# A change to a kernel

A Trainium2 kernel in raw Bass. Each change is traced through the code before it is run; then its result is given, and at the end why.

## The inputs

From the reference program:

~~~python
kernel_name = 'mk_adaln_d1_jaxref_r4_e992a8'
~~~

The reference program's inputs, by name, type and shape:

~~~text
L0_attn_x: float32 [2, 2048, 256]
L0_attn_Wq: float32 [256, 256]
L0_attn_bq: float32 [256]
L0_attn_Wk: float32 [256, 256]
L0_attn_bk: float32 [256]
L0_attn_Wv: float32 [256, 256]
L0_attn_bv: float32 [256]
L0_attn_Wo: float32 [256, 256]
L0_attn_bo: float32 [256]
L0_ffn_norm_gamma: float32 [256]
L0_ffn_slot_norm_gamma: float32 [256]
L0_ffn_slot_embeds: float32 [8, 128, 256]
L0_ffn_w1: float32 [8, 256, 1024]
L0_ffn_b1: float32 [8, 1024]
L0_ffn_w2: float32 [8, 1024, 256]
L0_ffn_b2: float32 [8, 256]
L0_c: float32 [2, 256]
L0_wmod: float32 [256, 1536]
~~~

## The kernel

This version passes the check below. Parts that the changes do not touch are left out, as marked.

~~~python
from contextlib import ExitStack
import concourse.bass as bass
from concourse import mybir
F32 = mybir.dt.float32
BF16 = mybir.dt.bfloat16
FP16 = mybir.dt.float16
I32 = mybir.dt.int32
U32 = mybir.dt.uint32
ALU = mybir.AluOpType
ACT = mybir.ActivationFunctionType
AX = mybir.AxisListType
P = 128
LN_EPS = 1e-5
GATE_MIN = 0.25
NORM_MIN = 1e-12
class Count:
    def __init__(self, base=0):
        self.base, self.n = base, 0
    def next(self):
        self.n += 1
        return self.base + self.n
class Area:
    def __init__(self, whole, start=0):
        self.whole, self.at = whole, start
# ... lines 25 to 37 left out
def row0(ap, i):
    names = "xyz"[:len(ap.shape) - 2]
    inner = " ".join(names)
    return ap[bass.ds(i, 1)].rearrange(f"o p {inner} -> (o p) {inner}")
def row(ap, i):
    names = "xyz"[:len(ap.shape) - 2]
    inner = " ".join(names)
    return ap[:, bass.ds(i, 1)].rearrange(f"p o {inner} -> p (o {names[0]}) {' '.join(names[1:])}")
def adaln_block(nc, x, Wq, bq, Wk, bk, Wv, bv, Wo, bo, gamma, slot_gamma, slot_embeds,
                w1, b1, w2, b2, c, wmod, out):
    B, L, D = x.shape
    E, S, _ = slot_embeds.shape
    HID = w1.shape[2]
    H = 16
    DH = D // H
    U = int(0.6 * 512)
    M = E * S
    NT = L // P
    DC = D // P
    HC = HID // P
    SCALE = 1.0 / DH ** 0.5
    RMS = D ** 0.5
    HALF = L // 2
    G = 4
    GW = G * P
    NG = NT // G
# ... lines 64 to 66 left out
    PAIRS = H // 2
# ... lines 68 to 76 left out
    opens = lambda u: u == 0 or UNITS[u - 1][0] < UNITS[u][0]
    LAST_FIRST_HALF = max(u for u in range(NU) if UNITS[u][2] == 0)
# ... lines 79 to 84 stand in the diff
    k_parts = [nc.dram_tensor(f"k_parts{b}", [3, D, KW], BF16).ap() for b in range(B)]
    heads_out = [nc.dram_tensor(f"heads_out{b}", [L * H, DH], F32).ap() for b in range(B)]
    mod_dram = nc.dram_tensor("mod_rows", [B, 6 * D], F32).ap()
    with ExitStack() as ctx:
        def sb(name, shape, dt=F32):
            return ctx.enter_context(nc.sbuf_tensor(name, shape, dt))
        def sem(name):
            return ctx.enter_context(nc.semaphore(name))
        PS = ctx.enter_context(nc.psum_tensor("psum", [P, 8, 512], F32))
        X = sb("x_res", [P, B, NT, D])
        Wqs, Wks, Wvs, Wos = (sb(n, [P, DC, D]) for n in ("Wq_sb", "Wk_sb", "Wv_sb", "Wo_sb"))
        WoG = sb("Wo_gated", [P, DC, D])
        boG = sb("bo_gated", [P, D])
        bqc, bkc = sb("bq_col", [P, DC]), sb("bk_col", [P, DC])
        bqB, bvB, boB = (sb(n, [P, D]) for n in ("bq_row", "bv_row", "bo_row"))
        gamB = sb("gamma_row", [P, D])
        modC = sb("mod_cols", [P, 2, DC, B])
        modR = sb("mod_rows_sb", [P, B, 4, D])
        SNT = sb("slots_T", [P, DC, M])
        b1s = sb("b1_cols", [P, E, HC])
        identF = sb("identF", [P, P])
# ... lines 106 to 113 left out
        stat6 = sb("stat6", [P, NT, 6])
        mv = sb("mean_var", [P, NT, 2])
        rs_v, rs_y, rs_a = sb("rs_v", [P, NT]), sb("rs_y", [P, NT]), sb("rs_a", [P, NT])
        rstd = sb("rstd", [P, NT])
        rms = sb("rms", [P, NT])
        ss = sb("sumsq", [P, NT])
# ... lines 120 to 124 left out
        XN = XN1[:, :, 0:D]
# ... lines 126 to 197 left out
        W1 = a.take([DC, HID])
        W2 = a.take([HC, D])
        B2 = a.take([D])
# ... lines 201 to 203 left out
        CM = a.take([M])
        AO = a.take([4, D])
        AT = a.take([2, D])
        sq = a.take([D])
# ... lines 208 to 213 left out
        Y = a.take([2, D])
# ... lines 215 to 218 left out
        nrm, z2, rz2 = (sb(n, [P, NT]) for n in ("nrm", "z2", "rz2"))
# ... lines 220 to 223 left out
        vstep, pstep = sem("vector_step"), sem("pool_step")
        consts_ready, sil_ready, mod_ready, mod_done = sem("consts_ready"), sem("sil_ready"), sem("mod_ready"), sem("mod_done")
        sn_ready, snT_ready, snT_done, setup_done = sem("sn_ready"), sem("snT_ready"), sem("snT_done"), sem("setup_done")
        var_ready, sqrt_done = sem("var_ready"), sem("sqrt_done")
# ... lines 228 to 236 left out
        wog_ready, ln1_ready = sem("wo_gated_ready"), sem("ln1_ready")
# ... lines 238 to 248 left out
        os_ready, oT_ready, oT_used, on_ready = sem("os_ready"), sem("oT_ready"), sem("oT_used"), sem("on_ready")
        pads_ready = sem("pads_ready")
# ... lines 251 to 256 stand in the diff
        w1_in, w2_in = sem("w1_in"), sem("w2_in")
        cmax_done, cmT_ready, diag_ready, mxb_ready, mxr_ready = (
# ... lines 259 to 262 left out
        e2_ready, e2x_ready, e2T_ready, y_ready, y_done = sem("e2_ready"), sem("e2x_ready"), sem("e2T_ready"), sem("y_ready"), sem("y_done")
# ... lines 264 to 268 left out
        heads_rows = [h.rearrange("(t p h) d -> t p (h d)", p=P, h=H) for h in heads_out]
        @block.sync
        def _(sp):
# ... lines 272 to 312 left out
            def head_to_sbuf(b, i, par):
                h0 = i * (2 * DH) + par * DH
                sp.wait_ge(base_ready, b * (H * NT) + i * 32 + (par + 1) * NT)
                at = 0
# ... lines 317 to 319 left out
                at = 0
# ... lines 321 to 334 left out
            def queries_to_sbuf(b, g):
                col = (g // 2) * GW + (g % 2) * HALF
                if g == 3:
                    sp.wait_ge(qnT_ready, b * NT + G)
                for cc in range(DC):
                    sp.dma_start(QG[:, g % 3, cc], q_parts[b][:, cc * P:(cc + 1) * P, col:col + GW].rearrange("r p n -> p r n")).then_inc(qg_in[g % 3], 16)
            def attention_keys(b):
                sp.wait_ge(pads_ready, 3 * (b + 1))
                with sp.Fori(0, PAIRS) as i:
                    for par in range(2):
                        h0 = i * (2 * DH) + par * DH
                        sp.wait_ge(k2_used, b * H + i * 2 + (par + 1))
                        at = 0
# ... lines 348 to 360 stand in the diff
                    sp.wait_ge(scattered[k], B * PAIRS * CH * 16)
# ... lines 362 to 374 stand in the diff
                        sp.wait_ge(y_done, b * NT + i * 2 + (par + 3))
                        sp.dma_start(row0(out_v[b], i * 2 + par), Y[:, par]).then_inc(y_out[par], 16)
# ... lines 377 to 380 left out
            for g in range(3):
                queries_to_sbuf(0, g)
            for u in range(NU):
                parts_to_dram(1, u)
                if u == share(G + 1)[-1]:
                    queries_to_sbuf(0, 3)
# ... lines 387 to 401 stand in the diff
                sp.wait_ge(y_out[par], B * (NT // 2) * 16)
            sp.wait_ge(zero_out, 64)
        @block.gpsimd
        def _(pool):
            g = nc.gpsimd
            ps = Count()
# ... lines 408 to 416 left out
            pool.wait_ge(pstep, ps.next())
# ... lines 418 to 427 left out
            def hdiff(b, i):
# ... lines 429 to 431 left out
                for cc in range(DC):
                    g.tensor_tensor(HD[:, cc].rearrange("p (a n) -> p a n", a=2), hT(2 * i + 1, cc), hT(2 * i, cc), ALU.subtract).then_inc(hd_ready, 1)
            def third_part(b, u):
                pool.wait_ge(part2_ready, b * NU + u + 1)
                g.tensor_tensor(SPL[:, u % SLOTS, 2], R1[:, u % 3], SPL[:, u % SLOTS, 1], ALU.subtract).then_inc(parts_ready, 1)
                if u % 10 == 0:
                    hdiff(b, u // 10)
            def normalised(b, k):
                pool.wait_ge(xT_ready, b * 8 + (k - 1) * 2)
                for j in range(G):
                    t = (k // 2) * G + (k % 2) * (NT // 2) + j
                    last = g.tensor_scalar(XH[:, k % 2, j], X[:, b, t], mv[:, t, 0:1], rstd[:, t:t + 1], ALU.subtract, ALU.mult)
                last.then_inc(xhat_ready, 1)
            def value_bias(b, t):
# ... lines 446 to 451 stand in the diff
                NMv = NM[:].rearrange("p t h r -> p (t h) r")
                g.tensor_copy(NMv[:, :, 0], nm).then_inc(pstep, 1)
                pool.wait_ge(pstep, ps.next())
                g.tensor_tensor(nmr, nm, NMv[:, :, 0], ALU.subtract).then_inc(pstep, 1)
                pool.wait_ge(pstep, ps.next())
                g.tensor_copy(NMv[:, :, 1], nmr).then_inc(pstep, 1)
                pool.wait_ge(pstep, ps.next())
                g.tensor_tensor(NMv[:, :, 2], nmr, NMv[:, :, 1], ALU.subtract).then_inc(nm_ready, 1)
# ... lines 460 to 525 left out
                    normalised(1, 3)
# ... lines 527 to 532 stand in the diff
            pads(1)
# ... lines 534 to 537 left out
        def _(act):
# ... lines 539 to 544 left out
            last.then_inc(ss_ready, 1)
            act.wait_ge(var_ready, 1)
            s.activation(rs_y[:], rs_v[:], ACT.Sqrt).then_inc(sqrt_done, 1)
# ... lines 548 to 584 left out
            def attend(b):
                def take_queries(i, par, n):
                    act.wait_ge(gathered, b * H + i * 2 + (n + 3))
                    s.activation(QS[0:TERMS + 5, par, 0:U], PS[0:TERMS + 5, 4, 0:U], ACT.Identity).then_inc(qs_ready, 1)
                def exps(i, par, gs):
                    for k in gs:
# ... lines 591 to 593 left out
                        slot = k % 4
                        s.activation(PX[:, slot, :, 0:U], PS[:, 2 * (k % 2):2 * (k % 2) + 2, 0:U], ACT.Exp, scale=SCALE).then_inc(p_ready, 1)
                take_queries(0, 0, 0)
                def act_head(i, par, more):
                    exps(i, par, range(0, 7))
                    if more:
                        take_queries(i, 1 - par, par + 1)
# ... lines 601 to 620 stand in the diff
                def turned(i, par, n):
                    act.wait_ge(xsT_ready, b * NT + i * 2 + (n + 1))
                    s.activation(XT[:, par], PS[:, par, 0:D].rearrange("p (c n) -> p c n", c=DC), ACT.Identity).then_inc(xt_ready, 1)
                def keep_logits(i, par):
                    act.wait_ge(lg_ready, b * NT + i * 2 + (par + 1))
                    s.activation(row(LS, i * 2 + par), PS[:, 2 + 2 * par:4 + 2 * par].rearrange("p a n -> p (a n)"), ACT.Identity).then_inc(lg_copied, 1)
# ... lines 627 to 634 left out
                for k in range(2):
                    act.wait_ge(mxb_ready, 2 * b + k + 1)
                    s.activation(MXR[:, k * 512:(k + 1) * 512], PS[:, 6 + k], ACT.Identity).then_inc(mxr_ready, 1)
# ... lines 638 to 641 left out
                    s.activation(E1[:, NT // 2:NT], E1[:, NT // 2:NT], ACT.Exp).then_inc(e1_ready, 1)
# ... lines 643 to 652 stand in the diff
                    s.activation(E2[:, par], LS[:, t] if isinstance(t, int) else row(LS, t), ACT.Exp, bias=nrm[:, bass.ds(t, 1)],
                                 accum_out=z2[:, bass.ds(t, 1)]).then_inc(e2_ready, 1)
                def combine_turned(i, par):
                    act.wait_ge(e2x_ready, b * NT + i * 2 + (par + 1))
                    act.wait_ge(y_ready, b * NT + i * 2 + (par + 1))
# ... lines 658 to 669 stand in the diff
            act.wait_ge(mod_in, 16 * 6)
# ... lines 671 to 684 left out
            maxima(1)
# ... lines 686 to 695 stand in the diff
            v = nc.vector
            vs = Count()
            def refine(n, out_, mult):
                a_, y_, v_ = rs_a[:, 0:n], rs_y[:, 0:n], rs_v[:, 0:n]
                v.reciprocal(a_, y_).then_inc(vstep, 1)
                dve.wait_ge(vstep, vs.next())
                v.tensor_tensor(a_, a_, v_, ALU.mult).then_inc(vstep, 1)
                dve.wait_ge(vstep, vs.next())
                v.tensor_tensor(a_, a_, y_, ALU.add).then_inc(vstep, 1)
                dve.wait_ge(vstep, vs.next())
                v.reciprocal(a_, a_).then_inc(vstep, 1)
                dve.wait_ge(vstep, vs.next())
                v.tensor_scalar(out_, a_, 2.0 * mult, None, ALU.mult).then_inc(vstep, 1)
                dve.wait_ge(vstep, vs.next())
            dve.wait_ge(sil_ready, 1)
            v.tensor_scalar(ce, ce, 1.0, None, ALU.add).then_inc(vstep, 1)
# ... lines 712 to 819 left out
            def maxima(b):
                def row_maximum(i, par, t):
# ... lines 822 to 825 left out
                    v.tensor_tensor_reduce(SC[:, t % 4], PS[:, 4 + 2 * (t % 2):6 + 2 * (t % 2)].rearrange("p a n -> p (a n)"), SC[:, t % 4], 1.0, -3.0e38,
                                           ALU.add, ALU.max, SMX[:, i * 2 + par, t:t + 1]).then_inc(max_done, 1)
# ... lines 828 to 833 stand in the diff
                v.tensor_scalar(negmax[:].rearrange("p t h -> p h t"), SMX, -1.0, None, ALU.mult)
                v.tensor_tensor(spars[:].rearrange("p t h -> p h t"), SMX, SMN, ALU.subtract).then_inc(vstep, 1)
                dve.wait_ge(vstep, vs.next())
# ... lines 837 to 844 left out
                dve.wait_ge(vstep, vs.next())
                spTf = spT.rearrange("p k n -> p (k n)")
                for q in range(ROUNDS):
                    for k in range(3):
                        last = v.tensor_scalar(cmpo[:, k], spTf, cand.bitcast(F32)[:, k:k + 1], 0.0, ALU.is_ge, ALU.add, accum_out=cnt[:, k:k + 1])
# ... lines 850 to 855 stand in the diff
                    v.tensor_reduce(picked, pick, AX.X, ALU.max).then_inc(vstep, 1)
                    v.tensor_scalar(steps, steps, 2, None, ALU.logical_shift_right).then_inc(vstep, 1)
                    vs.next()
                    dve.wait_ge(vstep, vs.next())
                    v.tensor_tensor(found, found, picked, ALU.bitwise_xor).then_inc(vstep, 1)
                    dve.wait_ge(vstep, vs.next())
                    v.tensor_tensor(cand, steps, found.to_broadcast([P, 3]), ALU.bitwise_xor).then_inc(vstep, 1)
                    dve.wait_ge(vstep, vs.next())
                thr = found.bitcast(F32)[:, 0:1]
                v.tensor_scalar(masks[:, 0], spT, thr, None, ALU.is_gt)
                v.tensor_scalar(masks[:, 1], spT, thr, None, ALU.is_equal).then_inc(masks_ready, 1)
# ... lines 867 to 872 stand in the diff
                v.tensor_copy(totS, PS[:, 7, H:2 * H]).then_inc(vstep, 1)
                dve.wait_ge(vstep, vs.next())
                th = lambda ap: ap.rearrange("p (t h) -> p t h", h=H)
                v.tensor_tensor(th(rA), th(PS[:, 6, NT * H:2 * NT * H]), totS.rearrange("p (o h) -> p o h", o=1).to_broadcast([P, NT, H]), ALU.add)
                v.tensor_tensor(rB, PS[:, 6, 0:NT * H], MK[:, 0], ALU.mult).then_inc(vstep, 1)
                dve.wait_ge(vstep, vs.next())
                v.tensor_tensor(rA, rA, MK[:, 1], ALU.mult).then_inc(vstep, 1)
                dve.wait_ge(vstep, vs.next())
                v.tensor_tensor(rA, rA, rB, ALU.add).then_inc(vstep, 1)
                dve.wait_ge(vstep, vs.next())
                v.tensor_tensor(rB, MK[:, 0], MK[:, 1], ALU.add).then_inc(vstep, 1)
                dve.wait_ge(vstep, vs.next())
                v.tensor_scalar(rB, rB, -float(2 * L), float(2 * L), ALU.mult, ALU.add).then_inc(vstep, 1)
                dve.wait_ge(vstep, vs.next())
                v.tensor_tensor(rank[:].rearrange("p t h -> p (t h)"), rA, rB, ALU.add).then_inc(rank_ready, 1)
                dve.wait_ge(rank_ready, b + 1)
            def attend(b):
# ... lines 890 to 896 left out
                def build(i, par, n):
# ... lines 898 to 902 left out
                    v.tensor_copy(SK[:, par, :, TERMS:TERMS + 3], NM[:, :, bass.ds(h, 1)].rearrange("p t o r -> p t (o r)")).then_inc(sk_ready, 1)
                def indices(i, par, n):
                    dve.wait_ge(idx_ready, b * H + i * 2 + (n + 1))
                    dve.wait_ge(scattered[par], b * (PAIRS * CH * 16) + (i * (CH * 16) + (n // 2) * CH * 16))
                    v.tensor_scalar(IDX[:, par], PS[:, 7, CH * P:CH * P + CH], hcol[:, bass.ds(i * 2 + n, 1)], None, ALU.add).then_inc(idx_used, 1)
# ... lines 908 to 910 left out
                def finish(i, par, n):
                    dve.wait_ge(oT_ready, b * H + i * 2 + (n + 1))
# ... lines 913 to 919 stand in the diff
                        build(i, par, par + 2)
                        onehot(i, par, par + 2)
                    if not first:
                        finish(i, 1 - par, par - 1)
                    indices(i, par, par)
                    take_out(i, par)
# ... lines 926 to 930 left out
                for par in range(2):
# ... lines 932 to 985 stand in the diff
                    t = i * 2 + n
                    v.scalar_tensor_tensor(out=XS[:, par], in0=XN[:, t] if isinstance(t, int) else row(XN, t), scalar=rms[:, bass.ds(t, 1)], in1=gamB[:],
                                           op0=ALU.mult, op1=ALU.mult).then_inc(xs_ready, 1)
                def maxima(i, par):
                    t = i * 2 + par
                    tile = LS[:, t] if isinstance(t, int) else row(LS, t)
                    dve.wait_ge(lg_copied, b * NT + i * 2 + (par + 3))
                    dve.wait_ge(cmax_done, b * (NT + 1) + i * 2 + (par + 1))
                    v.tensor_tensor(CM, CM, tile, ALU.max).then_inc(cmax_done, 1)
# ... lines 995 to 1031 left out
                def hidden(e):
                    dve.wait_ge(h_ready, b * E + e + 1)
                    dve.wait_ge(eo_ready, b * E + e)
                    v.tensor_tensor(HBs, PS[:, 2:4].rearrange("p a (j n) -> p (a j) n", n=P),
                                    b1s[:, bass.ds(e, 1)].rearrange("p o j -> p (o j)").rearrange("p (j o) -> p j o", o=1).to_broadcast([P, HC, P]),
                                    ALU.add).then_inc(hb_ready, 1)
# ... lines 1038 to 1045 left out
                n0 = vs.base + vs.n
                dve.wait_ge(mxr_ready, 2 * b + 1)
                dve.wait_ge(zero_out, 64)
# ... lines 1049 to 1070 stand in the diff
                    if UNITS[u][0] < NG - 1:
                        normalised(UNITS[u][0] + 1)
# ... lines 1073 to 1078 left out
            v.memset(rs_a[:], 0.0).then_inc(ln1_ready, 2)
            maxima(0)
            select(0)
# ... lines 1082 to 1091 stand in the diff
            mm, tr = nc.tensor.matmul, nc.tensor.transpose
            pe.sem_inc(k2_used, 2)
            pe.sem_inc(gathered, 2)
            pe.sem_inc(p_used, 2)
            pe.sem_inc(aoT_ready, 4)
# ... lines 1097 to 1100 left out
            pe.sem_inc(at_ready, 2)
            pe.sem_inc(x1_done, 2)
            pe.sem_inc(lg_copied, 2)
            pe.sem_inc(y_ready, 2)
            pe.sem_inc(y_done, 2)
# ... lines 1106 to 1168 left out
            def maxima(b):
# ... lines 1170 to 1198 left out
                with pe.Fori(0, PAIRS - 1) as i:
                    for par in range(2):
# ... lines 1201 to 1206 stand in the diff
                for k in range(2):
                    last = tr(PS[:, 6, k * P:(k + 1) * P], spf[:, k * P:(k + 1) * P], identF[:])
# ... lines 1209 to 1211 left out
                for q in range(ROUNDS):
                    pe.wait_ge(cnt_ready, b * ROUNDS + q + 1)
                    mm(PS[:, 7, 0:3], same_head[:], cnt[:, 0:3], start=True, stop=True).then_inc(tot_ready, 1)
                    natural(b, q)
                    if b == 0:
                        for u in share(q):
# ... lines 1218 to 1224 stand in the diff
                last.then_inc(mkT_ready, 1)
                pe.wait_ge(mk_ready, b + 1)
                for k in range(1, NT):
                    w = (NT - k) * H
                    mm(PS[:, 6].rearrange("p (g n) -> p g n", g=2)[:, :, k * H:NT * H], onesB[:], MK[:, :, 0:w], start=(k == 1), stop=False, skip_group_check=True)
                mm(PS[:, 6], below[:], MK.rearrange("p g n -> p (g n)"), start=False, stop=True, skip_group_check=True)
# ... lines 1231 to 1234 left out
            def attend(b):
# ... lines 1236 to 1303 left out
                pe_head(PAIRS - 1, 0, False, 1)
                pe_head(PAIRS - 1, 1, False, 0)
                turn(PAIRS - 1, 1)
# ... lines 1307 to 1331 stand in the diff
                    for cc in range(DC):
                        last = tr(PS[:, par, cc * P:(cc + 1) * P], XS[:, par, cc * P:(cc + 1) * P], identF[:])
# ... lines 1334 to 1372 left out
                def hidden(e):
# ... lines 1374 to 1378 left out
                    pe.wait_ge(w1_in, b * (E * 16) + e * 16 + 16)
                    pe.wait_ge(hb_ready, b * E + e)
                    pe.wait_ge(slt_ready, b * E + e + 1)
                    for j in range(HC):
                        for cc in range(DC):
                            last = mm(PS[:, 2 + j // 4, (j % 4) * P:(j % 4 + 1) * P], W1[:, cc, j * P:(j + 1) * P], SLT[:, cc], start=(cc == 0), stop=(cc == DC - 1))
                    last.then_inc(h_ready, 1)
# ... lines 1386 to 1396 stand in the diff
                    for e in range(E):
                        last = tr(PS[:, 2 * par + e // 4, (e % 4) * P:(e % 4 + 1) * P], E2[:, par, e * P:(e + 1) * P], identF[:])
                    last.then_inc(e2x_ready, 1)
                def mix(i, par):
                    pe.wait_ge(e2T_ready, b * NT + i * 2 + (par + 1))
                    pe.wait_ge(y_done, b * NT + i * 2 + (par + 1))
                    for e in range(E):
                        last = mm(PS[:, 4 + par, 0:D], E2T[:, par, e], EO[:, e], start=(e == 0), stop=(e == E - 1))
                    last.then_inc(y_ready, 1)
# ... lines 1406 to 1426 left out
            pe.wait_ge(resid_ready, B * NU)
            pe.wait_ge(kbarp_ready, B)
            pe.wait_ge(qn_ready, NT)
            attend(0)
            maxima(1)
# ... lines 1432 to 1442 stand in the diff
        'L0_ffn_w1', 'L0_ffn_b1', 'L0_ffn_w2', 'L0_ffn_b2', 'L0_c', 'L0_wmod']
_OUTS = [((2, 2048, 256), 'float32')]
# ... lines 1445 to 1461 left out
~~~

## The check

Each version is built for the chip and then run in the instruction-level simulator with its race detector on. The run must end, and the outputs must be finite and agree with the reference within bounds. A version can fail by a data race, a semaphore race, a deadlock, NaN or inf, wrong values, a read of memory that it has not written, or a refusal by the build. The simulator fills memory that was never written with NaN and refuses most reads of bytes that still belong to an earlier tile.

## Change 1, to the kernel above

~~~diff
--- before.py
+++ after.py
@@ -79,6 +79,7 @@
     K2 = K1 + HALF
     KW = K2 + HALF
     share = lambda q: range(q * NU // ROUNDS, (q + 1) * NU // ROUNDS)
+    tiles_of_head = lambda h: () if h < 2 else (h - 2,) if h < H - 2 else (NT - 4 + 2 * (h % 2), NT - 3 + 2 * (h % 2))
     token_tile = lambda t: (t // G // 2) * G + (t // G % 2) * (NT // 2) + t % G
     assert (B, L, D, S, HID, NT * H) == (2, 2048, 256, P, 1024, 256) and UP % 2 == 0
     q_parts = [nc.dram_tensor(f"q_parts{b}", [3, D, L], BF16).ap() for b in range(B)]
@@ -251,6 +252,7 @@
         scattered = [sem(f"scattered{i}") for i in range(2)]
         ao_in = [sem(f"ao_in{i}") for i in range(4)]
         aoT_ready, at_ready, wo_ready, x1_done = sem("aoT_ready"), sem("at_ready"), sem("wo_ready"), sem("x1_done")
+        boG_ready, x_biased = sem("bo_gated_ready"), sem("x_biased")
         xh2_ready, h2_ready, ss_ready = sem("xh2_ready"), sem("h2_ready"), sem("ss_ready")
         xs_ready, xsT_ready, xt_ready, lg_ready, xn_ready = sem("xs_ready"), sem("xsT_ready"), sem("xt_ready"), sem("lg_ready"), sem("xn_ready")
         lg_copied = sem("lg_copied")
@@ -348,13 +350,15 @@
                         for n in (3, 2, 1):
                             sp.dma_start(K2S[par][at:at + n * DH, :], k_parts[b][0:n, bass.ds(h0, DH), K1:KW]).then_inc(k2_in[par], 16)
                             at += n * DH
-            def heads_to_sbuf(b, n0, n1):
+            def head_rows(b, t):
+                n = (4, 2)[b]
+                sp.wait_ge(aoT_ready, b * NT + t + 5 - n)
+                sp.dma_start(AO[:, t % n], heads_rows[b][t]).then_inc(ao_in[t % n], 16)
+            def first_rows(b):
                 for k in range(2):
                     sp.wait_ge(scattered[k], (b + 1) * PAIRS * CH * 16)
-                with sp.Fori(n0, n1) as i:
-                    for j in range(4):
-                        sp.wait_ge(aoT_ready, b * NT + i * 4 + (j + 1))
-                        sp.dma_start(AO[:, j], row0(heads_rows[b], i * 4 + j)).then_inc(ao_in[j], 16)
+                for t in range((4, 2)[b]):
+                    head_rows(b, t)
             def weights(b):
                 sp.wait_ge(oT_used, B * H)
                 for k in range(2):
@@ -362,13 +366,16 @@
                 if b:
                     for par in range(2):
                         sp.wait_ge(y_out[par], b * (NT // 2) * 16)
-                with sp.Fori(0, E) as e:
+                for e in range(E):
                     sp.wait_ge(h_ready, b * E + e)
-                    sp.dma_start(W1, row0(w1.rearrange("e (c p) n -> e p c n", p=P), e)).then_inc(w1_in, 16)
+                    sp.dma_start(W1, w1[e].rearrange("(c p) n -> p c n", p=P)).then_inc(w1_in, 16)
                     sp.wait_ge(eo_ready, b * E + e)
-                    sp.dma_start(W2, row0(w2.rearrange("e (j p) n -> e p j n", p=P), e)).then_inc(w2_in, 16)
+                    sp.dma_start(W2, w2[e].rearrange("(j p) n -> p j n", p=P)).then_inc(w2_in, 16)
+                    if b == 0 and e < E - 1:
+                        for par in range(2):
+                            head_rows(1, 2 * e + 2 + par)
                     sp.wait_ge(eo_done, b * E + e)
-                    sp.dma_start(B2, b2[bass.ds(e, 1), :].to_broadcast([P, D])).then_inc(w2_in, 16)
+                    sp.dma_start(B2, b2[e:e + 1, :].to_broadcast([P, D])).then_inc(w2_in, 16)
             def results(b):
                 with sp.Fori(0, NT // 2) as i:
                     for par in range(2):
@@ -387,15 +394,17 @@
             attention_keys(0)
             first_heads(1)
             other_heads(1)
-            for g in range(NG):
+            for g in range(3):
                 queries_to_sbuf(1, g)
             sp.wait_ge(base_ready, 2 * NT + B * H * NT)
-            heads_to_sbuf(0, 0, NT // 4)
+            first_rows(0)
+            queries_to_sbuf(1, 3)
+            for t in range(4, NT):
+                head_rows(0, t)
             attention_keys(1)
-            heads_to_sbuf(1, 0, 1)
+            first_rows(1)
             weights(0)
             results(0)
-            heads_to_sbuf(1, 1, NT // 4)
             weights(1)
             results(1)
             for par in range(2):
@@ -446,6 +455,11 @@
                 tt = token_tile(t)
                 pool.wait_ge(v_copied, b * NT + t + 1)
                 g.tensor_tensor(V[:, tt, :, 0:DH], V[:, tt, :, 0:DH], bvB[:].rearrange("p (h d) -> p h d", h=H), ALU.add).then_inc(v_done, 1)
+            def output_bias(b):
+                gated = (boB, boG)[b]
+                g.tensor_tensor(gated[:], boB[:], modR[:, b, 0], ALU.mult).then_inc(boG_ready, 1)
+                pool.wait_ge(boG_ready, B - b)
+                g.tensor_tensor(X[:, b], X[:, b], gated[:].rearrange("p (o d) -> p o d", o=1).to_broadcast([P, NT, D]), ALU.add).then_inc(x_biased, 1)
             def shifts(b):
                 pool.wait_ge(sp_ready, b + 1)
                 nm = negmax[:].rearrange("p t h -> p (t h)")
@@ -527,6 +541,8 @@
             pool.wait_ge(qk_ready, B * NU)
             pads(0)
             attend(0)
+            for b in reversed(range(B)):
+                output_bias(b)
             shifts(1)
             for t in range(NT):
                 value_bias(1, t)
@@ -601,20 +617,25 @@
                     exps(i, par, range(7, 8))
                 for h in range(H):
                     act_head(h // 2, h % 2, h < H - 1)
-            def project_heads(b):
-                act.wait_ge(oT_used, H * (b + 1))
-                with act.Fori(0, NT // 2) as i:
-                    for par in range(2):
-                        act.wait_ge(aoT_ready, b * NT + i * 2 + (par + 5))
-                        s.activation(AT[:, par], PS[:, par, 0:D], ACT.Identity).then_inc(at_ready, 1)
-                act.wait_ge(var_ready, 4 + 2 * b)
+                    if b == 1:
+                        if h == 1:
+                            root(4)
+                        for t in tiles_of_head(h - 1):
+                            square(0, t)
+                if b == 1:
+                    for t in tiles_of_head(H - 1):
+                        square(0, t)
+                    root(5)
+            def take_heads(b, t, i=0):
+                act.wait_ge(aoT_ready, b * NT + i * 2 + (t + 5))
+                s.activation(AT[:, t % 2], (PS[:, 2], PS[:, 5])[b][:, t % 2 * D:(t % 2 + 1) * D], ACT.Identity).then_inc(at_ready, 1)
+            def root(n):
+                act.wait_ge(var_ready, n)
                 s.activation(rs_y[:], rs_v[:], ACT.Sqrt).then_inc(sqrt_done, 1)
-                with act.Fori(0, NT) as t:
-                    act.wait_ge(h2_ready, b * NT + t + 1)
-                    act.wait_ge(ss_ready, b * NT + t + 1)
-                    s.activation(sq, row(XN, t), ACT.Square, accum_out=ss[:, bass.ds(t, 1)]).then_inc(ss_ready, 1)
-                act.wait_ge(var_ready, 5 + 2 * b)
-                s.activation(rs_y[:], rs_v[:], ACT.Sqrt).then_inc(sqrt_done, 1)
+            def square(b, t):
+                act.wait_ge(h2_ready, b * NT + t + 1)
+                act.wait_ge(ss_ready, b * NT + t + 1)
+                s.activation(sq, XN[:, t], ACT.Square, accum_out=ss[:, t:t + 1]).then_inc(ss_ready, 1)
             def experts(b):
                 for k in range(2):
                     act.wait_ge(scattered[k], B * PAIRS * CH * 16)
@@ -643,10 +664,16 @@
                 def gelu(e):
                     act.wait_ge(hb_ready, b * E + e + 1)
                     s.activation(HBs, HBs, ACT.Gelu).then_inc(hg_ready, 1)
+                def rows_turned(e):
+                    if b == 0:
+                        for par in range(2):
+                            take_heads(1, par, e)
                 dispatch(0, 0)
                 with act.Fori(0, E - 1) as e:
                     dispatch(e, 1)
+                    rows_turned(e)
                     gelu(e)
+                rows_turned(E - 1)
                 gelu(E - 1)
                 def combine_exp(i, par, n):
                     t = i * 2 + n
@@ -658,12 +685,23 @@
                     s.activation(E2T[:, par].rearrange("p e n -> p (e n)"), PS[:, 2 * par:2 * par + 2].rearrange("p a n -> p (a n)"), ACT.Identity).then_inc(e2T_ready, 1)
                 act.wait_ge(eo_ready, (b + 1) * E)
                 act.wait_ge(eo_done, (b + 1) * E)
+                if b == 0:
+                    root(6)
                 combine_exp(0, 0, 0)
                 combine_exp(0, 1, 1)
-                with act.Fori(0, NT // 2 - 1) as i:
-                    for par in range(2):
-                        combine_turned(i, par)
-                        combine_exp(i, par, par + 2)
+                if b == 0:
+                    for t in range(NT - 2):
+                        combine_turned(t // 2, t % 2)
+                        combine_exp(t // 2, t % 2, t % 2 + 2)
+                        for k in range(2 * t, min(2 * t + 2, NT)):
+                            square(1, k)
+                        if t == NT // 2:
+                            root(7)
+                else:
+                    with act.Fori(0, NT // 2 - 1) as i:
+                        for par in range(2):
+                            combine_turned(i, par)
+                            combine_exp(i, par, par + 2)
                 for par in range(2):
                     combine_turned(NT // 2 - 1, par)
             deviations(0)
@@ -686,10 +724,9 @@
             for q in range(ROUNDS):
                 take_natural(1, q)
                 take_values(1, q)
-            project_heads(0)
+                take_heads(0, q)
             attend(1)
             experts(0)
-            project_heads(1)
             experts(1)
         @block.vector
         def _(dve):
@@ -828,6 +865,40 @@
                 for h in range(H):
                     for t in range(NT):
                         row_maximum(h // 2, h % 2, t)
+            def add_heads(b, t, i=0):
+                xt = X[:, b, t] if isinstance(i, int) else row(X[:, b], i * 2 + t)
+                at = stat6[:, t] if isinstance(i, int) else row(stat6[:], i * 2 + t)
+                if isinstance(i, int) and t == 0:
+                    dve.wait_ge(x_biased, B)
+                dve.wait_ge(wo_ready, b * NT + i * 2 + (t + 1))
+                v.tensor_tensor(xt, xt, PS[:, ((4, 6), (6, 7))[b][t % 2], 0:D], ALU.add).then_inc(x1_done, 1)
+                dve.wait_ge(x1_done, b * NT + i * 2 + (t + 3))
+                v.bn_stats(at, xt)
+            def spread(b):
+                v.memset(rs_a[:], 0.0).then_inc(vstep, 1)
+                dve.wait_ge(vstep, vs.next())
+                for t in range(NT):
+                    last = v.bn_aggr(mv[:, t], stat6[:, t])
+                last.then_inc(vstep, 1)
+                dve.wait_ge(vstep, vs.next())
+                v.tensor_scalar(rs_v[:], mv[:, :, 1], LN_EPS, None, ALU.add).then_inc(var_ready, 1)
+            def spread_roots(b):
+                dve.wait_ge(sqrt_done, 4 + 2 * b)
+                refine(NT, rstd[:], 1.0)
+            def second_norm(b, tiles):
+                for t in tiles:
+                    v.scalar_tensor_tensor(out=XN[:, t], in0=X[:, b, t], scalar=mv[:, t, 0:1], in1=modR[:, b, 2],
+                                           op0=ALU.subtract, op1=ALU.mult).then_inc(xh2_ready, 1)
+                for t in tiles:
+                    dve.wait_ge(xh2_ready, b * NT + t + 1)
+                    v.scalar_tensor_tensor(out=XN[:, t], in0=XN[:, t], scalar=rstd[:, t:t + 1], in1=modR[:, b, 1],
+                                           op0=ALU.mult, op1=ALU.add).then_inc(h2_ready, 1)
+            def row_norms(b):
+                v.memset(CM, -3.0e38).then_inc(cmax_done, 1)
+                dve.wait_ge(ss_ready, 1 + NT * (b + 1))
+                v.tensor_scalar(rs_v[:], ss[:], NORM_MIN * NORM_MIN, None, ALU.max).then_inc(var_ready, 1)
+                dve.wait_ge(sqrt_done, 5 + 2 * b)
+                refine(NT, rms[:], RMS)
             def select(b):
                 dve.wait_ge(relu_done, (b + 1) * (H * 17) + 2)
                 dve.wait_ge(max_done, (b + 1) * (H * NT) + 4)
@@ -850,6 +921,8 @@
                     last.then_inc(cnt_ready, 1)
                     if b == 0 and q:
                         split_units(1, share(q - 1))
+                    if b == 1 and q > 1:
+                        add_heads(0, q - 2)
                     dve.wait_ge(tot_ready, b * ROUNDS + q + 1)
                     v.scalar_tensor_tensor(out=pick, in0=PS[:, 7, 0:3], scalar=U - 0.5, in1=steps, op0=ALU.is_ge, op1=ALU.mult).then_inc(vstep, 1)
                     dve.wait_ge(vstep, vs.next())
@@ -867,6 +940,9 @@
                 if b == 0:
                     split_units(1, share(ROUNDS - 1))
                     second_part(1, NU - 1)
+                else:
+                    for t in range(NT - 2, NT):
+                        add_heads(0, t)
                 dve.wait_ge(mkT_ready, b + 1)
                 v.tensor_copy(MK.rearrange("p g n -> p (g n)"), PS[:, 6].bitcast(BF16)[:, 0:4 * P]).then_inc(mk_ready, 1)
                 dve.wait_ge(prefix_ready, b + 1)
@@ -913,7 +989,7 @@
                     v.tensor_reduce(OR, PS[:, 7, 0:CH * P].rearrange("p (j g d) -> p j d g", g=4, d=32)[:, :, 0:DH + 1], AX.X, ALU.add).then_inc(oT_used, 1)
                     dve.wait_ge(oT_used, b * H + i * 2 + (n + 1))
                     v.reciprocal(ORr, OR[:, :, DH]).then_inc(vstep, 1)
-                    dve.wait_ge(vstep, i * 2 + (vs.base + vs.n + n + 1))
+                    dve.wait_ge(vstep, vs.next() if b else i * 2 + (vs.base + vs.n + n + 1))
                     v.tensor_tensor(ON[:, par], OR[:, :, 0:DH], ORr.rearrange("p (j o) -> p j o", o=1).to_broadcast([P, CH, DH]), ALU.mult).then_inc(on_ready, 1)
                 def dve_head(i, par, first, last):
                     if not last:
@@ -932,54 +1008,26 @@
                     build(0, par, par)
                     onehot(0, par, par)
                 for cc in range(DC):
-                    v.tensor_tensor(WoG[:, cc], Wos[:, cc], modR[:, b, 0], ALU.mult)
-                v.tensor_tensor(boG[:], boB[:], modR[:, b, 0], ALU.mult).then_inc(wog_ready, 1)
-                dve_head(0, 0, True, False)
-                dve_head(0, 1, False, False)
-                with dve.Fori(1, PAIRS - 1) as i:
-                    for par in range(2):
-                        dve_head(i, par, False, False)
-                dve_head(PAIRS - 1, 0, False, True)
-                dve_head(PAIRS - 1, 1, False, True)
-                finish(PAIRS - 1, 1, 1)
-                vs = Count(vs.base + vs.n + H)
-            def project_heads(b):
-                nonlocal vs
-                n0 = vs.base + vs.n
-                with dve.Fori(0, NT // 2) as i:
-                    for par in range(2):
-                        xt = row(X[:, b], i * 2 + par)
-                        v.tensor_tensor(xt, xt, boG[:], ALU.add).then_inc(vstep, 1)
-                        dve.wait_ge(vstep, i * 2 + (n0 + par + 1))
-                        dve.wait_ge(wo_ready, b * NT + i * 2 + (par + 1))
-                        v.tensor_tensor(xt, xt, PS[:, 2 + par, 0:D], ALU.add).then_inc(x1_done, 1)
-                        dve.wait_ge(x1_done, b * NT + i * 2 + (par + 3))
-                        v.bn_stats(row(stat6[:], i * 2 + par), xt)
-                vs = Count(n0 + NT)
-                v.memset(rs_a[:], 0.0).then_inc(vstep, 1)
-                dve.wait_ge(vstep, vs.next())
-                for t in range(NT):
-                    last = v.bn_aggr(mv[:, t], stat6[:, t])
-                last.then_inc(vstep, 1)
-                dve.wait_ge(vstep, vs.next())
-                v.tensor_scalar(rs_v[:], mv[:, :, 1], LN_EPS, None, ALU.add).then_inc(var_ready, 1)
-                dve.wait_ge(sqrt_done, 4 + 2 * b)
-                refine(NT, rstd[:], 1.0)
-                with dve.Fori(0, NT // 2) as i:
-                    for par in range(2):
-                        t = i * 2 + par
-                        v.scalar_tensor_tensor(out=row(XN, t), in0=row(X[:, b], t), scalar=mv[:, bass.ds(t, 1), 0], in1=modR[:, b, 2],
-                                               op0=ALU.subtract, op1=ALU.mult).then_inc(xh2_ready, 1)
-                    for par in range(2):
-                        t = i * 2 + par
-                        dve.wait_ge(xh2_ready, b * NT + i * 2 + (par + 1))
-                        v.scalar_tensor_tensor(out=row(XN, t), in0=row(XN, t), scalar=rstd[:, bass.ds(t, 1)], in1=modR[:, b, 1],
-                                               op0=ALU.mult, op1=ALU.add).then_inc(h2_ready, 1)
-                v.memset(CM, -3.0e38).then_inc(cmax_done, 1)
-                dve.wait_ge(ss_ready, 1 + NT * (b + 1))
-                v.tensor_scalar(rs_v[:], ss[:], NORM_MIN * NORM_MIN, None, ALU.max).then_inc(var_ready, 1)
-                dve.wait_ge(sqrt_done, 5 + 2 * b)
-                refine(NT, rms[:], RMS)
+                    last = v.tensor_tensor(WoG[:, cc], Wos[:, cc], modR[:, b, 0], ALU.mult)
+                last.then_inc(wog_ready, 1)
+                if b == 1:
+                    spread(0)
+                    for h in range(H):
+                        dve_head(h // 2, h % 2, h == 0, h >= H - 2)
+                        if h == 2:
+                            spread_roots(0)
+                        second_norm(0, tiles_of_head(h))
+                    finish(PAIRS - 1, 1, 1)
+                else:
+                    dve_head(0, 0, True, False)
+                    dve_head(0, 1, False, False)
+                    with dve.Fori(1, PAIRS - 1) as i:
+                        for par in range(2):
+                            dve_head(i, par, False, False)
+                    dve_head(PAIRS - 1, 0, False, True)
+                    dve_head(PAIRS - 1, 1, False, True)
+                    finish(PAIRS - 1, 1, 1)
+                    vs = Count(vs.base + vs.n + H)
             def experts(b):
                 nonlocal vs
                 def xn_tile(i, par, n):
@@ -1049,22 +1097,47 @@
                 shift0(0, 0)
                 dve.wait_ge(mxr_ready, 2 * b + 2)
                 dve_expert(0, True, False)
+                if b == 0:
+                    for par in range(2):
+                        add_heads(1, par)
                 with dve.Fori(1, E - 1) as e:
                     dve_expert(e, False, False)
+                    if b == 0:
+                        for par in range(2):
+                            add_heads(1, par, e)
                 dve_expert(E - 1, False, True)
+                if b == 0:
+                    for t in range(NT - 2, NT):
+                        add_heads(1, t)
+                    vs = Count(n0 + 2 * E - 1)
+                    spread(1)
+                    n0 = vs.base + vs.n + 1 - 2 * E
                 expert_out(E - 1, 0)
                 vs = Count(n0 + 2 * E)
-                n0 = vs.base + vs.n
-                with dve.Fori(0, NT // 2) as i:
-                    for par in range(2):
-                        t = i * 2 + par
-                        dve.wait_ge(e2_ready, b * NT + i * 2 + (par + 1))
-                        v.reciprocal(rz2[:, bass.ds(t, 1)], z2[:, bass.ds(t, 1)]).then_inc(vstep, 1)
-                        dve.wait_ge(vstep, i * 2 + (n0 + par + 1))
-                        dve.wait_ge(y_ready, b * NT + i * 2 + (par + 3))
+                if b == 0:
+                    spread_roots(1)
+                def result(i, par, step):
+                    t = i * 2 + par
+                    dve.wait_ge(e2_ready, b * NT + i * 2 + (par + 1))
+                    v.reciprocal(rz2[:, bass.ds(t, 1)], z2[:, bass.ds(t, 1)]).then_inc(vstep, 1)
+                    dve.wait_ge(vstep, step)
+                    dve.wait_ge(y_ready, b * NT + i * 2 + (par + 3))
+                    if b or not isinstance(i, int) or i:
                         dve.wait_ge(y_out[par], b * (NT // 2 * 16) + i * 16)
-                        v.scalar_tensor_tensor(out=Y[:, par], in0=PS[:, 4 + par, 0:D], scalar=rz2[:, bass.ds(t, 1)], in1=row(X[:, b], t), op0=ALU.mult, op1=ALU.add).then_inc(y_done, 1)
-                vs = Count(n0 + NT)
+                    v.scalar_tensor_tensor(out=Y[:, par], in0=PS[:, 4 + par, 0:D], scalar=rz2[:, bass.ds(t, 1)], in1=row(X[:, b], t), op0=ALU.mult, op1=ALU.add).then_inc(y_done, 1)
+                if b == 0:
+                    for t in range(NT):
+                        if t < NT // 2:
+                            second_norm(1, (2 * t, 2 * t + 1))
+                        result(t // 2, t % 2, vs.next())
+                        if t == NT // 2 - 1:
+                            row_norms(1)
+                else:
+                    n0 = vs.base + vs.n
+                    with dve.Fori(0, NT // 2) as i:
+                        for par in range(2):
+                            result(i, par, i * 2 + (n0 + par + 1))
+                    vs = Count(n0 + NT)
             normalised(0)
             for u in range(NU):
                 if opens(u):
@@ -1082,10 +1155,9 @@
             attend(0)
             maxima(1)
             select(1)
-            project_heads(0)
             attend(1)
+            row_norms(0)
             experts(0)
-            project_heads(1)
             experts(1)
         @block.tensor
         def _(pe):
@@ -1201,6 +1273,24 @@
                         pe_maxima(i, par, False)
                 pe_maxima(PAIRS - 1, 0, False)
                 pe_maxima(PAIRS - 1, 1, True)
+            def turn_heads(b, t, i=0):
+                if b:
+                    pe.wait_ge(ao_in[t % 2], NT // 4 * 16 + i * 16 + (t // 2 * 16 + 16))
+                else:
+                    pe.wait_ge(ao_in[t % 4], t // 4 * 16 + 16)
+                pe.wait_ge(at_ready, b * NT + i * 2 + (t + 1))
+                slot = AO[:, t % (4, 2)[b]]
+                for cc in range(DC):
+                    last = tr(PS[:, (2, 5)[b], t % 2 * D + cc * P:t % 2 * D + (cc + 1) * P], slot[:, cc * P:(cc + 1) * P], identF[:])
+                last.then_inc(aoT_ready, 1)
+            def project_tile(b, t, i=0):
+                if isinstance(i, int) and t == 0:
+                    pe.wait_ge(wog_ready, b + 1)
+                pe.wait_ge(at_ready, b * NT + i * 2 + (t + 3))
+                pe.wait_ge(x1_done, b * NT + i * 2 + (t + 1))
+                for cc in range(DC):
+                    last = mm(PS[:, ((4, 6), (6, 7))[b][t % 2], 0:D], AT[:, t % 2, cc * P:(cc + 1) * P], WoG[:, cc], start=(cc == 0), stop=(cc == DC - 1))
+                last.then_inc(wo_ready, 1)
             def select(b):
                 pe.wait_ge(sp_ready, b + 1)
                 spf = spars[:].rearrange("p t h -> p (t h)")
@@ -1218,7 +1308,14 @@
                             unit(1, u)
                     else:
                         value_tile(1, q)
+                        turn_heads(0, q)
+                        if q:
+                            project_tile(0, q - 1)
+                if b == 1:
+                    project_tile(0, NT - 1)
                 pe.wait_ge(masks_ready, b + 1)
+                if b == 1:
+                    pe.wait_ge(x1_done, NT + 2)
                 mT = PS[:, 6].bitcast(BF16)
                 for k in range(4):
                     last = tr(mT[:, k * P:(k + 1) * P], masks[:, k // 2, k % 2], identB[:])
@@ -1307,25 +1404,6 @@
                 pe.wait_ge(p_ready, (b + 1) * 128 + 2)
                 pe.wait_ge(idx_used, (b + 1) * H)
                 pe.wait_ge(oT_used, (b + 1) * H)
-            def project_heads(b):
-                pe.wait_ge(wog_ready, b + 1)
-                with pe.Fori(0, NT // 4) as i:
-                    for h2 in range(2):
-                        for par in range(2):
-                            j = h2 * 2 + par
-                            pe.wait_ge(ao_in[j], b * (NT // 4 * 16) + i * 16 + 16)
-                            pe.wait_ge(at_ready, b * NT + i * 4 + (j + 1))
-                            for cc in range(DC):
-                                last = tr(PS[:, par, cc * P:(cc + 1) * P], AO[:, j, cc * P:(cc + 1) * P], identF[:])
-                            last.then_inc(aoT_ready, 1)
-                        for par in range(2):
-                            j = h2 * 2 + par
-                            pe.wait_ge(at_ready, b * NT + i * 4 + (j + 3))
-                            pe.wait_ge(x1_done, b * NT + i * 4 + (j + 1))
-                            for cc in range(DC):
-                                last = mm(PS[:, 2 + par, 0:D], AT[:, par, cc * P:(cc + 1) * P], WoG[:, cc], start=(cc == 0), stop=(cc == DC - 1))
-                            last.then_inc(wo_ready, 1)
-                pe.wait_ge(x1_done, NT * (b + 1) + 2)
             def experts(b):
                 def turn_tile(i, par, n):
                     pe.wait_ge(xs_ready, b * NT + i * 2 + (n + 1))
@@ -1386,11 +1464,23 @@
                 pe.wait_ge(xn_ready, NT * (b + 1))
                 pe.wait_ge(lg_copied, NT * (b + 1) + 2)
                 slots(0)
+                if b == 0:
+                    for par in range(2):
+                        turn_heads(1, par)
                 hidden(0)
+                if b == 0:
+                    for par in range(2):
+                        project_tile(1, par)
                 with pe.Fori(1, E) as e:
                     slots(e)
+                    if b == 0:
+                        for par in range(2):
+                            turn_heads(1, par, e)
                     outputs(e, 1)
                     hidden(e)
+                    if b == 0:
+                        for par in range(2):
+                            project_tile(1, par, e)
                 outputs(E - 1, 0)
                 def turn_weights(i, par, n):
                     pe.wait_ge(e2_ready, b * NT + i * 2 + (n + 1))
@@ -1432,11 +1522,9 @@
             select(1)
             pe.wait_ge(v_copied, B * NT)
             pe.wait_ge(qn_ready, B * NT)
-            project_heads(0)
             attend(1)
             experts(0)
             pe.wait_ge(y_done, NT + 2)
-            project_heads(1)
             experts(1)
 _INS = ['L0_attn_x', 'L0_attn_Wq', 'L0_attn_bq', 'L0_attn_Wk', 'L0_attn_bk', 'L0_attn_Wv', 'L0_attn_bv',
         'L0_attn_Wo', 'L0_attn_bo', 'L0_ffn_norm_gamma', 'L0_ffn_slot_norm_gamma', 'L0_ffn_slot_embeds',
~~~

### Trace

**Step 1, the hunks in order.**
- `tiles_of_head`: a map from heads to second-norm tiles.
- New semaphores `boG_ready` and `x_biased`.
- SP: `head_rows`/`first_rows` replace `heads_to_sbuf` (AO slots, `ao_in`, `aoT_ready`). `weights` is unrolled and carries batch-1 rows. `queries_to_sbuf(1, 3)` moves.
- Pool: `output_bias` (boB, boG, X).
- ACT: `take_heads` (bank 2 for batch 0, bank 5 for batch 1, AT), `root`, `square`, `rows_turned`, and an unrolled combine.
- DVE: `add_heads` (banks 4/6, then 6/7), `spread`, `spread_roots`, `second_norm`, `row_norms`, new calls in select, attend and experts, and `vstep` counts.
- PE: `turn_heads`, `project_tile`, their placement, and the removed `project_heads`.

**Step 2, tile coverage.** NT=16 and H=16. Heads 0 and 1 give (), head 2 gives 0, head 13 gives 11, head 14 gives (12,13), head 15 gives (14,15). All 16 tiles appear once and in order. ACT's `tiles_of_head(h - 1)` at h=0 asks for -1, which is `h < 2`, so (). `xh2_ready` and `h2_ready` rise in tile order, as their waits expect.

**Step 3, the bias on Pool.** Does batch 0 overwrite boB before batch 1 has read it? Order is b=1 then b=0. At b=1, boG = boB*mod, then `wait_ge(boG_ready, 1)`. At b=0 boB is rewritten in place and the wait is for 2. The read is finished first. X is changed after Pool's `attend(0)`, and `add_heads` at t=0 waits `x_biased` for 2, the full count. Pool's batch-1 normalisation stands earlier in its program; the bodies of natural and value tiles are left out. The operands are SBUF only, legal for GpSimd.

**Step 4, AO slots.** Batch 0, t=4: wait `aoT_ready >= 5`, preload 4 plus turn 0, so slot 0 is free. Batch 1, t=0: wait for 19, turns 0 to 14 done, and the last user of slot 0 was t=12. Batch 1, t=1: wait for 20, all 16 done, and slot 1 was last used at t=13. Batch 1, t=2: wait for 21, its own turn 0. `ao_in[0]` is 64 after batch 0, and PE at e=0 waits `64 + 0 + 16`; at e=7 it waits 192, matching four plus eight loads. One load per semaphore is in flight.

**Step 5, can SP and PE hold each other in experts(0)?** At e=0 SP sends W1 and W2, then waits for turns 0 and 1, which PE issues after `slots(0)` from rows loaded by `first_rows(1)`. At e=1 SP waits `eo_ready >= 1`; PE's `outputs(0)` follows turns 2 and 3, whose rows went out at e=0. Rows 4 and 5 go after that, and PE wants them only at e=2. At e=6 rows 14 and 15 go, used at e=7. No cycle in the printed order; the bodies of `outputs` and `dve_expert` are left out.

**Step 6, select(1).** PE at round q turns tile q, then projects q-1. DVE adds q-2 at round q. q=2: `wo_ready >= 1`, from PE round 1. q=15: tile 13; tiles 14 and 15 follow the loop. `project_tile(0, 15)` needs `x1_done >= 16`, preload 2 plus 14 adds, which is met. Bank 6 is reused for `mT` only after `x1_done >= 18`. WoG is rewritten in attend(1) after DVE has seen `wo_ready` 16. AT slot q%2 is overwritten after turn q, and PE finishes matmuls in order, so project q-2 is done.

**Step 7, roots and counts.** `spread(0)` gives `var_ready` 4, `row_norms(0)` 5, `spread(1)` 6, `row_norms(1)` 7; ACT runs `root(4)` to `root(7)` in that order. Head 1 performs root 4, and DVE waits for it after head 2. In the combine, ACT's squares at t=7 need `h2_ready` 32, which DVE gives before `result(7)`; `row_norms(1)` then waits `ss_ready` 33. Root 7 comes at t=8, and `combine_turned(8)` needs `y_ready >= 9`, that is mix 6, not a later result. No deadlock shows.

**Step 8, `vstep`.** In attend(1) each finish takes `vs.next()`; refine's waits interleave in program order. In experts(0), `Count(n0 + 2 * E - 1)` allows 15 steps, `spread` adds two, and n0 moves by two, so the last `expert_out` has its number. Its own line is left out.

**Step 9, overlays.** XN and CM were already written before attend(1) and read after it, so they survive attention. The areas behind AT and sq cannot be traced fully, since lines 201 to 203 and 126 to 197 are left out.

**Step 10, the turned rows in PSUM.** The removed code put them in `PS[:, par, 0:D]`, two banks. The new code has `PS[:, (2, 5)[b], t % 2 * D + ...]`, two halves of one bank. Is PE's write of one half ordered with ACT's read of the other? For batch 1, e=0: `turn_heads(1, 0)` raises `aoT_ready` to 21. ACT's `take_heads(1, 0)` waits for exactly 21 and reads bank 5, columns 0 to 255. PE goes straight on to `turn_heads(1, 1)`, which waits `at_ready >= 16 + 0 + 2 = 18`. That semaphore already stands at 2 + 16 = 18. `ao_in[1] >= 80` comes from `first_rows(1)` and has nothing to do with ACT's copy. So PE writes columns 256 to 511 of bank 5 on all 128 partitions while ACT may be reading the same bank.

A middle trip, e=3: `at_ready >= 24` is met by the copies up to batch-1 tile 5; tile 6's copy is again unordered with turn 7. At e=7 the value is 32, with tile 14's copy left open. The next ordering wait, in `project_tile`, comes after both turns and `hidden`.

**Step 11, what the rule says.** The Trainium skill's PSUM page states that TensorE writing and ScalarE reading one bank in one quadrant collide even at disjoint columns, and that ordering must be by bank and quadrant. The bytes are disjoint, so only a check by bank sees this. In select(1), bank 2 has the same lag of two; `value_tile`, left out, may or may not order it. In experts nothing is printed between the two turns.

**Step 12, weighing.** Counts, slots and roots close. What stays open is bank 5: PE's second turn against ACT's first copy, with a wait already met. Any later numerical fault would be secondary. The forecast is a bank conflict in experts(0), or earlier in bank 2; doubt remains whether the detector works by bank, and the values themselves should be right.

Verdict before the run: it fails with a data race (chance of passing: 47 in 100).

### Result

The version failed with a data race.

~~~text
PsumBankConflict: PSUM bank conflict (core 0): Activation READ(psum) and the earlier PE WRITE(psum) both use PSUM bank 2, partitions 0-31, and nothing orders them: the earlier instruction is PE instruction #3805 and engine Activation is only synchronized with PE instructions through #3794.
Prior Instruction I-10613 :  PE Matmult out=[dt.float32@psum_set+1408:[[4096, 128], [1, 128]]] in=[dt.float32@identF_set:[[128, 128], [1, 128]], dt.float32@work_area_set+10624:[[12160, 128], [1, 128]]] start_tensor_calc=True stop_tensor_calc=True is_transpose=True tile_size=(128, 128) tile_position=(0, 0)  update:S[aoT_ready]++1
Current Instruction I-2428 : ACT Activation wait:S[aoT_ready]>=5 out=[dt.float32@work_area_set+11264:[[12160, 128], [1, 256]]] in=[dt.float32@psum_set+1024:[[4096, 128], [1, 256]], 0, 1, 0] func=ActivationFunctionType.Identity  update:S[at_ready]++1
~~~

## Trying a fix

Steps 10 and 11 found it. The message's bank 2 is batch 0: ACT's wait for `aoT_ready` 5 is `take_heads(0, 0)`, and PE #3805 writes from psum+1408, the other half, in `turn_heads(0, 1)`. Bank 5 has the same slip.

~~~diff
--- before.py
+++ after.py
@@ -628,5 +628,5 @@
                     root(5)
             def take_heads(b, t, i=0):
-                act.wait_ge(aoT_ready, b * NT + i * 2 + (t + 5))
+                act.wait_ge(aoT_ready, b * NT + i * 2 + (6 if b else t + 5))
                 s.activation(AT[:, t % 2], (PS[:, 2], PS[:, 5])[b][:, t % 2 * D:(t % 2 + 1) * D], ACT.Identity).then_inc(at_ready, 1)
             def root(n):
@@ -1279,5 +1279,5 @@
                 else:
                     pe.wait_ge(ao_in[t % 4], t // 4 * 16 + 16)
-                pe.wait_ge(at_ready, b * NT + i * 2 + (t + 1))
+                pe.wait_ge(at_ready, b * NT + i * 2 + (t + 2 - b))
                 slot = AO[:, t % (4, 2)[b]]
                 for cc in range(DC):
~~~

Batch 0's turn now follows the previous copy, a count `project_tile` awaits next anyway. Batch 1's copies wait for both turns; the preceding `project_tile` already orders the next pair after them. PE's `hidden` gains no wait on ACT, so no new cycle appears. The risk is a second bank conflict hidden behind this one, through the left-out bodies that share banks 4 to 7, or a deadlock in left-out expert code. Chance of passing: 66 in 100.

The patched version passed the check.

The run confirms that both hunks together clear the bank conflict and bring no deadlock; it was not run on a chip, and neither hunk was tested alone. The patch cures the fault. It gives up, in batch 0, PE's turn of a tile during ACT's copy of the one before, and in batch 1, ACT's copy of a pair's first tile during the second turn. The packing into halves stays. The forecast's fear of a deadlock or second conflict rested on left-out bodies, and neither showed.

## Why change 1 failed

The rule is the one that step 11 takes from the Trainium skill's PSUM page: TensorE writes and ScalarE reads are to be ordered by bank and quadrant, disjoint columns included. Before the change `PS[:, par, 0:D]` gave each parity its own bank, so a wait that lagged two tiles behind ordered every reuse of a bank.

On a chip the page gives an error and mostly wrong read data whenever the two accesses overlap; that was not run here.

The trace in hindsight. The forecast was right. Step 10 decided it: two tiles in halves of one bank, with a wait already met. It worked the case in bank 5; step 11 gave bank 2 "the same lag of two", and bank 2 is what the message reports.

The result settles two doubts: the detector works by bank, and the left-out `value_tile` does not order this pair. Steps 3, 5, 8, 9 and 11 leaned partly on left-out lines, and said so. The failing run stopped at bank 2, so the bank 5 fault rests on the printed waits rather than on a message. The patched version orders that pair too, by making ACT's first copy wait for the second turn.

To carry over. When a change packs alternating PSUM tiles from two banks into halves of one, recount the waits on both sides: a lag of two that was enough per bank leaves the TensorE write unordered with the ScalarE read of the neighbouring half.
